# A change to a kernel

A Trainium2 kernel in raw Bass. Each change is traced through the code before it is run; then its result is given, and at the end why.

## The inputs

From the reference program:

~~~python
kernel_name = 'mk_gps_d4_gnn_r16_3df359'
~~~

The reference program's inputs, by name, type and shape:

~~~text
x: float32 [512, 768]
src: int32 [16384]
dst: int32 [16384]
L0_gnn_W1: float32 [768, 6144]
L0_gnn_a_src1: float32 [8, 768]
L0_gnn_a_dst1: float32 [8, 768]
L0_gnn_b1: float32 [6144]
L0_gnn_W2: float32 [6144, 768]
L0_gnn_a_src2: float32 [1, 768]
L0_gnn_a_dst2: float32 [1, 768]
L0_gnn_b2: float32 [768]
L0_mix_ln1_g: float32 [768]
L0_mix_ln1_b: float32 [768]
L0_mix_qkv_w: float32 [768, 2304]
L0_mix_qkv_b: float32 [2304]
L0_mix_w_orf: float32 [12, 64, 384]
L0_mix_proj_w: float32 [768, 768]
L0_mix_proj_b: float32 [768]
L0_mix_ln2_g: float32 [768]
L0_mix_ln2_b: float32 [768]
L0_mix_fc1_w: float32 [768, 3072]
L0_mix_fc1_b: float32 [3072]
L0_mix_fc2_w: float32 [3072, 768]
L0_mix_fc2_b: float32 [768]
L0_ffn_input_ids: int32 [1, 128]
L0_ffn_gate_w: float32 [768, 8]
L0_ffn_gate_bias: float32 [8]
L0_ffn_w1: float32 [8, 768, 192]
L0_ffn_w2: float32 [8, 192, 768]
L0_ffn_w3: float32 [8, 768, 192]
L0_ffn_w1s: float32 [768, 192]
L0_ffn_w2s: float32 [192, 768]
L0_ffn_w3s: float32 [768, 192]
L1_gnn_W1: float32 [768, 768]
L1_gnn_a_src1: float32 [8, 96]
L1_gnn_a_dst1: float32 [8, 96]
L1_gnn_b1: float32 [768]
L1_gnn_W2: float32 [768, 768]
L1_gnn_a_src2: float32 [1, 768]
L1_gnn_a_dst2: float32 [1, 768]
L1_gnn_b2: float32 [768]
L1_mix_ln_gamma: float32 [768]
L1_mix_ln_beta: float32 [768]
L1_mix_w_qkv: float32 [2304, 768]
L1_mix_w_proj: float32 [768, 768]
L1_mix_b_proj: float32 [768]
L1_ffn_fc1_w: float32 [192, 768]
L1_ffn_fc1_b: float32 [192]
L1_ffn_fc2_w: float32 [768, 192]
L1_ffn_fc2_b: float32 [768]
L1_ffn_gate_pair: float32 [6, 2, 768]
L1_ffn_atom_in_w: float32 [5, 192, 768]
L1_ffn_atom_in_b: float32 [5, 192]
L1_ffn_atom_out_w: float32 [5, 768, 192]
L1_ffn_atom_out_b: float32 [5, 768]
L1_ffn_balance_bias: float32 [6, 2]
L2_gnn_W: float32 [768, 768]
L2_gnn_b: float32 [768]
L2_mix_Wq: float32 [768, 768]
L2_mix_bq: float32 [768]
L2_mix_Wk: float32 [768, 768]
L2_mix_bk: float32 [768]
L2_mix_Wv: float32 [768, 768]
L2_mix_bv: float32 [768]
L2_mix_Wo: float32 [768, 768]
L2_mix_bo: float32 [768]
L2_ffn_shared_gate: float32 [768, 1536]
L2_ffn_shared_up: float32 [768, 1536]
L2_ffn_shared_down: float32 [1536, 768]
L2_ffn_routed_gate: float32 [3, 768, 1536]
L2_ffn_routed_up: float32 [3, 768, 1536]
L2_ffn_routed_down: float32 [3, 1536, 768]
L2_ffn_router_w: float32 [768, 3]
L2_ffn_routing_bias: float32 [3]
L3_gnn_W: float32 [768, 768]
L3_gnn_b: float32 [768]
L3_mix_qkv_w: float32 [768, 2304]
L3_mix_qkv_b: float32 [2304]
L3_mix_proj_w: float32 [768, 768]
L3_mix_proj_b: float32 [768]
L3_mix_fc1_w: float32 [768, 3072]
L3_mix_fc1_b: float32 [3072]
L3_mix_fc2_w: float32 [3072, 768]
L3_mix_fc2_b: float32 [768]
L3_mix_ln1_w: float32 [768]
L3_mix_ln1_b: float32 [768]
L3_mix_ln2_w: float32 [768]
L3_mix_ln2_b: float32 [768]
L3_ffn_router_w: float32 [768, 8]
L3_ffn_w1: float32 [8, 768, 192]
L3_ffn_b1: float32 [8, 192]
L3_ffn_w2: float32 [8, 192, 768]
L3_ffn_b2: float32 [8, 768]
~~~

## The kernel

This version passes the check below. Parts that the changes do not touch are left out, as marked.

~~~python
from contextlib import ExitStack, contextmanager
import concourse.bass as bass
import numpy as np
from concourse import mybir
F32 = mybir.dt.float32
F32R = mybir.dt.float32r
BF16 = mybir.dt.bfloat16
I32 = mybir.dt.int32
I16 = mybir.dt.int16
ALU = mybir.AluOpType
ACT = mybir.ActivationFunctionType
AX_X = mybir.AxisListType.X
P = 128
N = 512
D = 768
KC = D // P
NT = N // P
# ... lines 18 to 20 left out
HD = D // HEADS
ORF = 384
GAT = 8
C1 = D // GAT
C2 = C1 + 2
NCLS = 6
# ... lines 27 to 46 left out
V_GATE, V_ROUTE, V_BAL, NVEC = 0, 8, 12, 24
TURNS = dict(mix0=3 + 1 + 8, gnn0=16, ffn0=7, mix1=4, gnn1=2, ffn1=4, gnn2=1, mix2=4, ffn2=24, mix3=4, gnn3=1, mlp3=8, ffn3=6)
WHOLE = ("ffn1", "ffn3")
class Side:
    def __init__(self, eng, name, own, events):
        self.eng, self.name, self.own, self.events = eng, name, own, events
        self.seen, self.i, self.per, self.pending = {}, None, {}, {}
    def due(self, sem, k=1):
        n = self.seen[sem.name] = self.seen.get(sem.name, 0) + k
        return n if self.i is None else self.i * self.per.get(sem.name, 0) + n
# ... lines 57 to 59 left out
    def step(self, ins):
        ins.then_inc(self.own, 1)
        self.eng.wait_ge(self.own, self.due(self.own))
# ... lines 63 to 66 left out
        before, held = dict(self.seen), dict(self.pending)
# ... lines 68 to 78 left out
LOOP_EVENTS = {
    "edges/pe": {"dve_to_pe": 2},
# ... lines 81 to 105 stand in the diff
        "bank_free_by_act0": 1, "bank_free_by_act1": 1, "bank_free_by_act2": 1},
    "experts0/act": {"dve_to_act": 6, "tile_for_act": 6, "bank_free_by_act0": 1, "bank_free_by_act1": 1,
        "bank_free_by_act2": 1, "bank_free_by_act3": 1, "bank_free_by_act4": 1, "bank_free_by_act5": 1},
    "experts0/dve": {"tile_for_dve": 18, "bank_free_by_dve0": 2, "bank_free_by_dve1": 2, "bank_free_by_dve2": 2,
        "bank_free_by_dve3": 2, "bank_free_by_dve4": 2, "bank_free_by_dve5": 2, "act_to_dve": 6,
        "bank_free_by_dve6": 6},
# ... lines 112 to 117 left out
    "attention1/act": {"dve_to_act": 6, "tile_for_act": 2, "bank_free_by_act3": 1, "bank_free_by_act0": 1},
    "gat1/act": {"tile_for_act": 4, "bank_free_by_act2": 1, "bank_free_by_act3": 1, "bank_free_by_act4": 1,
        "bank_free_by_act5": 1},
    "attention1/dve": {"dve_own": 2, "tile_for_dve": 10, "bank_free_by_dve0": 1, "bank_free_by_dve1": 2,
        "bank_free_by_dve2": 1, "bank_free_by_dve3": 1, "bank_free_by_dve4": 2, "bank_free_by_dve5": 1,
        "act_to_dve": 8, "bank_free_by_dve6": 1, "bank_free_by_dve7": 1},
    "gat1/dve": {"dve_own": 22, "tile_for_dve": 4, "bank_free_by_dve0": 1, "bank_free_by_dve1": 1, "act_to_dve": 8,
        "bank_free_by_dve6": 1, "bank_free_by_dve7": 1},
# ... lines 126 to 136 left out
    "attention2/act": {"dve_to_act": 6, "tile_for_act": 2, "bank_free_by_act3": 1, "bank_free_by_act0": 1},
    "experts2/act": {"dve_to_act": 6, "tile_for_act": 6, "bank_free_by_act3": 1, "bank_free_by_act4": 1,
        "bank_free_by_act5": 1, "bank_free_by_act0": 1, "bank_free_by_act1": 1, "bank_free_by_act2": 1},
    "attention3/act": {"dve_to_act": 6, "tile_for_act": 2, "bank_free_by_act3": 1, "bank_free_by_act0": 1},
    "mlp3/act": {"tile_for_act": 6, "act_own": 6},
    "attention2/dve": {"dve_own": 2, "tile_for_dve": 10, "bank_free_by_dve0": 1, "bank_free_by_dve1": 2,
        "bank_free_by_dve2": 1, "bank_free_by_dve3": 1, "bank_free_by_dve4": 2, "bank_free_by_dve5": 1,
        "act_to_dve": 8, "bank_free_by_dve6": 1, "bank_free_by_dve7": 1},
    "experts2/dve": {"tile_for_dve": 13, "bank_free_by_dve0": 2, "bank_free_by_dve1": 2, "bank_free_by_dve2": 2,
        "bank_free_by_dve3": 2, "bank_free_by_dve4": 2, "bank_free_by_dve5": 2, "act_to_dve": 6,
        "bank_free_by_dve6": 1},
    "attention3/dve": {"dve_own": 2, "tile_for_dve": 10, "bank_free_by_dve0": 1, "bank_free_by_dve1": 2,
        "bank_free_by_dve2": 1, "bank_free_by_dve3": 1, "bank_free_by_dve4": 2, "bank_free_by_dve5": 1,
        "act_to_dve": 8, "bank_free_by_dve6": 1, "bank_free_by_dve7": 1},
    "mlp3/dve": {"tile_for_dve": 6, "bank_free_by_dve0": 1, "bank_free_by_dve1": 1, "bank_free_by_dve2": 1,
        "bank_free_by_dve3": 1, "bank_free_by_dve4": 1, "bank_free_by_dve5": 1, "act_to_dve": 6},
}
def build(nc, t, out, only=None, LOOP_EVENTS={}):
    parts = [p for p in TURNS if only is None or p in only]
# ... lines 156 to 163 left out
    with ctx:
        def sb(name, shape, dt=F32, where=ctx):
            return where.enter_context(nc.sbuf_tensor(name, shape, dt))
        def sem(name):
            return ctx.enter_context(nc.semaphore(name))
        raw = sb("raw", [P, 2, 3, KC, P])
        w_hi = sb("w_hi", [P, 2, 3, KC, P], F32R)
        w_lo = sb("w_lo", [P, 2, 3, KC, P], F32R)
        x = sb("x", [P, KC, N])
        acc = sb("acc", [P, KC, N])
        scr = sb("scr", [P, KC, N])
        aux = sb("aux", [P, 4, N])
# ... lines 176 to 181 stand in the diff
        small = sb("small", [P, KC, NSMALL])
        small_hi = sb("small_hi", [P, KC, NSMALL], F32R)
        small_lo = sb("small_lo", [P, KC, NSMALL], F32R)
        vecs = sb("vecs", [P, NVEC])
        counts = sb("counts", [P, NT, N], I16)
        no_edge = sb("no_edge", [P, NT, N], BF16)
        junk = sb("junk", [1, 16])
        ident = sb("ident", [P, P])
        ones = sb("ones", [P, P])
        ones_r = sb("ones_r", [P, P], F32R)
        ones_b = sb("ones_b", [P, 2], BF16)
        nv = sb("nv", [P, 16, NT])
        al = sb("al", [P, 2, NT, GAT])
        with ExitStack() as s:
            e_hi = sb("e_hi", [P, NT, N], F32R, s)
            e_lo = sb("e_lo", [P, NT, N], F32R, s)
# ... lines 198 to 206 left out
        with ExitStack() as s:
            q2 = sb("q2", [P, N], F32, s)
            k2 = sb("k2", [P, N], F32, s)
# ... lines 210 to 215 stand in the diff
            kv = sb("kv", [P, 2, P], F32, s)
# ... lines 217 to 230 left out
                rt = sb("rt", [P, 6, 32], F32, s2)
# ... lines 232 to 237 stand in the diff
        setup_done = sem("setup_done")
        pool_done = sem("pool_done")
        raw_in = [sem(f"raw_in{b}") for b in range(6)]
        w_high, w_split, w_used = sem("w_high"), sem("w_split"), sem("w_used")
        raw_used = sem("raw_used")
        tile_for = {"act": sem("tile_for_act"), "dve": sem("tile_for_dve")}
        bank_free = {r: [sem(f"bank_free_by_{r}{b}") for b in range(8)] for r in ("act", "dve")}
        act_to_dve, act_to_pe = sem("act_to_dve"), sem("act_to_pe")
        dve_to_act, dve_to_pe = sem("dve_to_act"), sem("dve_to_pe")
# ... lines 247 to 252 stand in the diff
        def _(sp):
# ... lines 254 to 270 left out
        def _(pool):
            pool.memset(ident[:, :], 0.0).then_inc(pool_done, 1)
# ... lines 273 to 297 left out
        def _(pe):
            S = Side(pe, "pe", None, LOOP_EVENTS)
            S.pending = {}
            def use(b):
                if S.pending.get(b):
                    reader = S.pending.pop(b)
                    pe.wait_ge(bank_free[reader][b], S.due(bank_free[reader][b]))
            def done(mm, b, reader):
                mm.then_inc(tile_for[reader], 1)
                S.pending[b] = reader
            def blocks(n=1):
                pe.wait_ge(w_split, S.due(w_split, n))
            owed = [0]
            def blocks_used(n=1, last=True):
                if not last:
                    owed[0] += n
                    return
                pe.matmul(ps[0:2, 7, 0:2], ones_b[:, :], ones_b[:, :], start=True, stop=True,
                          skip_group_check=True).then_inc(w_used, n)
            def whole_block(turn, b):
                pe.wait_ge(raw_in[b], turn * 16 + 16)
            def whole_block_used():
                pe.matmul(ps[0:2, 7, 0:2], ones_b[:, :], ones_b[:, :], start=True, stop=True,
                          skip_group_check=True).then_inc(raw_used, 1)
            def first_turn(p):
                return sum(TURNS[q] for q in parts[:parts.index(p)])
            def mm3(o, wh, wl, xh, xl, first, last):
                mm = pe.matmul(o, wh, xh, start=first, stop=False, skip_group_check=True)
                if owed[0]:
                    mm.then_inc(w_used, owed[0])
                    owed[0] = 0
                pe.matmul(o, wh, xl, start=False, stop=False, skip_group_check=True)
                return pe.matmul(o, wl, xh, start=False, stop=last, skip_group_check=True)
            def tile_t(b, g, j, X, reader, chunks=range(KC), c0=0, c1=N, since=None):
                use(b)
                for n, k in enumerate(chunks):
                    if since:
                        pe.wait_ge(dve_to_pe, since[k])
                    mm = mm3(ps[:, b, c0:c1], w_hi[:, g, j, k], w_lo[:, g, j, k], X[0][:, k, c0:c1], X[1][:, k, c0:c1],
                             n == 0, n == len(chunks) - 1)
# ... lines 338 to 344 stand in the diff
                        pe.wait_ge(dve_to_pe, since[2])
                    for j in range(3):
                        use(j)
                    for k in range(KC):
                        pe.wait_ge(dve_to_pe, since[k])
                        for j in range(3):
                            mm = mm3(ps[:, j], w_hi[:, 0, j, k], w_lo[:, 0, j, k], X[0][:, k], X[1][:, k], k == 0, k == KC - 1)
# ... lines 352 to 362 stand in the diff
                    for m in range(NT):
                        use(m)
                    for k in range(KC):
                        pe.wait_ge(dve_to_pe, since[k])
# ... lines 367 to 389 left out
            def graph_t(reader):
                hn = [B[h][:, :, :].rearrange("p k n -> p (k n)").rearrange("p (m d) -> p m d", m=NT) for h in range(2)]
                for j in range(KC):
                    use(j)
                    for m in range(NT):
                        mm = mm3(ps[:, j], hn[0][:, m, j * P:j * P + P], hn[1][:, m, j * P:j * P + P],
                                 e_hi[:, m], e_lo[:, m], m == 0, m == NT - 1)
                    done(mm, j, reader)
# ... lines 398 to 424 left out
            def gat_rows(g):
                if g == 0:
                    bcast(6, "dve")
                else:
                    bcast(2, "act")
                    bcast(3, "act", 1)
            def gat_den():
                use(6)
                for m in range(NT):
                    pe.wait_ge(dve_to_pe, S.due(dve_to_pe))
                    pe.matmul(ps[:, 6], ones_r[:, :], e_hi[:, m], start=m == 0, stop=False, skip_group_check=True)
# ... lines 436 to 441 stand in the diff
                        blocks(2)
                        for m in range(NT):
# ... lines 444 to 448 left out
                            for k in range(KC):
                                if g == m == 0:
                                    pe.wait_ge(dve_to_pe, normed[k])
# ... lines 452 to 527 left out
            def gelu_mlp(X, what):
                with S.loop(what, 4) as i:
                    turn_t(X, "act", normed, last=False)
                    for j in range(KC):
                        S.pending.pop(j)
                    turn_t(H, "dve", chunks_due(), staged=True)
# ... lines 534 to 608 left out
            def unpend():
                for b in list(S.pending):
                    use(b)
            def part(p):
                return p in parts
# ... lines 614 to 617 left out
            pe.wait_ge(loaded, 64)
            norm_twice()
# ... lines 620 to 642 stand in the diff
                graph_t("dve")
            if part("ffn0"):
# ... lines 645 to 831 left out
        def _(act):
# ... lines 833 to 835 left out
            def freed(ins, b):
                ins.then_inc(bank_free["act"][b], 1)
                act.wait_ge(bank_free["act"][b], S.due(bank_free["act"][b]))
            def mark(sem):
                marks[0] = (marks[0] + 1) % 7
                act.activation(junk[:, marks[0]:marks[0] + 1], ones[0:1, 0:1], ACT.Copy).then_inc(sem, 1)
            def load_rows(n):
                if not first_rows[0]:
                    act.wait_ge(rows_free, S.due(rows_free))
                first_rows[0] = False
                n = bass.ds(n, 1)
                act.dma_start(rows[:, :, :], t["rows"][n].rearrange("o a d -> (o a) d").partition_broadcast(P))\
                   .then_inc(rows_in, 16)
            def col(name, n=0):
                c = COL[name] + n
                return cols[:, c:c + 1] if isinstance(c, int) else cols[:, bass.ds(c, 1)]
# ... lines 852 to 908 left out
            def head_output(bias, from_psum=False):
                for s in range(KC + 1):
                    if s < KC:
                        q = 2 * (s % 2)
                        if from_psum:
                            act.wait_ge(tile_for["act"], S.due(tile_for["act"]))
                            src = ps[:, s]
                        else:
                            act.wait_ge(dve_to_act, S.due(dve_to_act))
                            src = scr[:, s]
# ... lines 919 to 924 left out
                            r.then_inc(act_to_dve, 1)
# ... lines 926 to 931 stand in the diff
                       .then_inc(orf_in, 16)
# ... lines 933 to 963 left out
            def gelu_mlp(what, bias, func):
                with S.loop(what, 4) as i:
                    for j in range(KC):
                        act.wait_ge(tile_for["act"], S.due(tile_for["act"]))
                        S.step(act.activation(ps[:, j], ps[:, j], func, bias=col(bias, i * KC + j)))
                        act.copy(H[0][:, j], ps[:, j]).then_inc(act_to_dve, 1)
# ... lines 970 to 978 left out
            def router_exp():
                act.wait_ge(dve_to_act, S.due(dve_to_act))
                act.activation(gate_s[:, 1], gate_s[:, 0], ACT.Exp).then_inc(act_to_dve, 1)
            act.dma_start(src_i[:, :], t["src"]).then_inc(edges_in, 16)
# ... lines 983 to 986 left out
            act.dma_start(vecs[:, :], t["vecs"].partition_broadcast(P)).then_inc(loaded, 16)
            act.wait_ge(loaded, 64)
# ... lines 989 to 1012 stand in the diff
                for m in range(NT):
                    act.copy(bn[:, m], an[:, m]).then_inc(act_to_dve, 1)
                edge_weights()
            if "ffn0" in parts:
                norm(x, acc, A)
                act.wait_ge(dve_to_act, S.due(dve_to_act))
                act.activation(gate_s[:, 2], gate_s[:, 1], ACT.Exp, scale=-1.0).then_inc(act_to_dve, 1)
# ... lines 1020 to 1143 left out
        def _(dve):
# ... lines 1145 to 1148 left out
            def freed(ins, b):
                ins.then_inc(bank_free["dve"][b], 1)
                dve.wait_ge(bank_free["dve"][b], S.due(bank_free["dve"][b]))
            def mark(sem):
                marks[0] = (marks[0] + 1) % 7
                dve.memset(junk[:, 8 + marks[0]:9 + marks[0]], 0.0).then_inc(sem, 1)
            def col(name, n=0):
                c = COL[name] + n
                return cols[:, c:c + 1] if isinstance(c, int) else cols[:, bass.ds(c, 1)]
            def low(X, j, v, beta=None):
                dve.wait_ge(act_to_dve, S.due(act_to_dve))
                if beta:
                    dve.scalar_tensor_tensor(out=X[1][:, j], in0=v, scalar=col(beta, j), in1=X[0][:, j], op0=ALU.add,
                                             op1=ALU.subtract).then_inc(dve_to_pe, 1)
                    return
                dve.tensor_tensor(X[1][:, j], v, X[0][:, j], ALU.subtract).then_inc(dve_to_pe, 1)
# ... lines 1165 to 1222 left out
            def features_n():
                for g in range(2):
                    for m in range(NT):
                        c = slice(384 * g, 384 * g + 384)
                        dve.wait_ge(act_to_dve, S.due(act_to_dve))
                        ins = dve.tensor_tensor(bn[1][:, m, c], sn[:, m, c], bn[0][:, m, c], ALU.subtract)
                return ins
# ... lines 1230 to 1259 left out
            def edge_weights():
                def low_e(m):
                    dve.tensor_tensor(e_lo[:, m], scr[:, m], e_hi[:, m], ALU.subtract).then_inc(dve_to_pe, 1)
                for m in range(NT):
# ... lines 1264 to 1270 left out
                    if m >= 1:
# ... lines 1272 to 1280 stand in the diff
                    if s < KC and not from_psum:
# ... lines 1282 to 1290 left out
                    if s >= 2:
                        j = s - 2
# ... lines 1293 to 1298 stand in the diff
                    c = slice(384 * g, 384 * g + 384)
                    dve.wait_ge(tile_for["dve"], S.due(tile_for["dve"]))
                    freed(dve.tensor_tensor(accn[:, m, c], ps[:, b, 0:384], accn[:, m, c], ALU.add), b)
            def add_t(dst, bias=None):
                for j in range(KC):
                    dve.wait_ge(tile_for["dve"], S.due(tile_for["dve"]))
                    if bias:
                        ins = dve.scalar_tensor_tensor(out=dst[:, j], in0=ps[:, j], scalar=col(bias, j), in1=dst[:, j],
                                                       op0=ALU.add, op1=ALU.add)
                    else:
                        ins = dve.tensor_tensor(dst[:, j], ps[:, j], dst[:, j], ALU.add)
# ... lines 1310 to 1470 left out
            with S.loop("edges", EC // 2) as i:
                for c in range(2):
                    dve.wait_ge(tile_for["dve"], S.due(tile_for["dve"]))
                    for r, f in enumerate((src_f, dst_f)):
                        ins = dve.tensor_scalar(hot[:, c, r], iota[:, :], f[:, bass.ds(i * 2 + c, 1)], None, ALU.is_equal)
                    ins.then_inc(dve_to_pe, 1)
            dve.wait_ge(tile_for["dve"], S.due(tile_for["dve"], 2))
            for m in range(NT):
                dve.tensor_copy(aux[:, m], ps[:, m]).then_inc(bank_free["dve"][m], 1)
                dve.wait_ge(bank_free["dve"][m], S.due(bank_free["dve"][m]))
                dve.tensor_copy(counts[:, m], aux[:, m]).then_inc(dve_to_pe, 1)
# ... lines 1482 to 1488 left out
            if "mix0" in parts:
# ... lines 1490 to 1517 stand in the diff
                    dve.wait_ge(act_to_dve, S.due(act_to_dve))
                    dve.tensor_tensor(bn[1][:, m], accn[:, m], bn[0][:, m], ALU.subtract)
# ... lines 1520 to 1764 left out
def weight_stream(v, parts):
    out = []
    def cols_of(w):
        out.extend(w[:, 384 * g:384 * g + 384] for g in range(w.shape[1] // 384))
# ... lines 1769 to 1783 left out
    if "mix0" in parts:
        w = v["L0_mix_qkv_w"]
        thirds(w[:, 0:D], w[:, D:2 * D], w[:, 2 * D:])
        cols_of(v["L0_mix_proj_w"])
# ... lines 1788 to 1798 stand in the diff
        def packed(j):
# ... lines 1800 to 1815 left out
        cols_of(np.concatenate([padded(w, 256, 1) for w in ups], 1))
# ... lines 1817 to 1857 left out
def lay_out(v, parts):
# ... lines 1859 to 1865 left out
    rows = np.zeros((NROWS, 2, D), np.float32)
    rows[0:8, 0], rows[0:8, 1] = v["L0_gnn_a_src1"], v["L0_gnn_a_dst1"]
    rows[ROW_L0B, 0], rows[ROW_L0B, 1] = v["L0_gnn_a_src2"][0], v["L0_gnn_a_dst2"][0]
    rows[ROW_L1, 0], rows[ROW_L1, 1] = v["L1_gnn_a_src1"].reshape(D), v["L1_gnn_a_dst1"].reshape(D)
    rows[ROW_L1B, 0], rows[ROW_L1B, 1] = v["L1_gnn_a_src2"][0], v["L1_gnn_a_dst2"][0]
    rows[ROW_KV0] = v["L0_mix_qkv_b"].reshape(3, D)[1:]
    rows[ROW_KV2, 0], rows[ROW_KV2, 1] = v["L2_mix_bk"], v["L2_mix_bv"]
    rows[ROW_KV3] = v["L3_mix_qkv_b"].reshape(3, D)[1:]
# ... lines 1874 to 1877 left out
    made = {
        "x": t_layout(v["x"].T),
# ... lines 1880 to 1885 stand in the diff
        "vecs": vecs,
        "orf": v["L0_mix_w_orf"].reshape(3, 4, HD, ORF).transpose(0, 2, 1, 3).reshape(3, HD, 4 * ORF),
# ... lines 1888 to 1895 left out
def kernel(**inputs):
# ... lines 1897 to 1903 stand in the diff
    build(nc, t, out, list(TURNS), LOOP_EVENTS)
    r = run_bass_kernel_spmd(nc, [{k + "_dram": a for k, a in arrays.items()}], core_ids=[0])
    return r.results[0]["out_dram"].transpose(1, 0, 2).reshape(D, N).T
~~~

## The check

Each version is built for the chip and then run in the instruction-level simulator with its race detector on. The run must end, and the outputs must be finite and agree with the reference within bounds. A version can fail by a data race, a semaphore race, a deadlock, NaN or inf, wrong values, a read of memory that it has not written, or a refusal by the build. The simulator fills memory that was never written with NaN and refuses most reads of bytes that still belong to an earlier tile.

## Change 1, to the kernel above

~~~diff
--- before.py
+++ after.py
@@ -81,25 +81,11 @@
     "performer/pe": {"dve_to_pe": 4, "act_to_pe": 4, "bank_free_by_dve7": 4, "w_split": 6, "bank_free_by_dve0": 4,
         "bank_free_by_dve1": 4, "bank_free_by_dve2": 2, "bank_free_by_act3": 8, "bank_free_by_act4": 8,
         "bank_free_by_act5": 8, "bank_free_by_act6": 4},
-    "mlp0/pe": {"dve_to_pe": 6, "bank_free_by_dve4": 1, "bank_free_by_dve5": 1, "bank_free_by_dve0": 1, "bank_free_by_dve1": 1, "bank_free_by_dve2": 1, "bank_free_by_dve3": 1, "w_split": 12},
     "performer/act": {"dve_to_act": 4, "tile_for_act": 28, "orf_in": 16, "bank_free_by_act3": 8,
         "bank_free_by_act4": 8, "bank_free_by_act5": 8, "bank_free_by_act6": 4},
-    "mlp0/act": {"tile_for_act": 6, "act_own": 6},
     "edges/dve": {"tile_for_dve": 2},
     "performer/dve": {"dve_own": 8, "tile_for_dve": 14, "bank_free_by_dve0": 4, "bank_free_by_dve1": 4,
         "bank_free_by_dve2": 2, "act_to_dve": 2, "bank_free_by_dve7": 4},
-    "mlp0/dve": {"tile_for_dve": 6, "bank_free_by_dve0": 1, "bank_free_by_dve1": 1, "bank_free_by_dve2": 1,
-        "bank_free_by_dve3": 1, "bank_free_by_dve4": 1, "bank_free_by_dve5": 1, "act_to_dve": 6},
-    "gat0/pe": {"dve_to_pe": 13, "bank_free_by_dve4": 2, "bank_free_by_dve5": 2, "bank_free_by_dve6": 2,
-        "bank_free_by_dve0": 3, "bank_free_by_dve1": 3, "bank_free_by_dve2": 2, "bank_free_by_dve3": 2,
-        "w_split": 12, "bank_free_by_act3": 2, "bank_free_by_act4": 1, "bank_free_by_act5": 1,
-        "bank_free_by_act0": 2, "bank_free_by_act1": 2, "bank_free_by_act2": 2},
-    "gat0/act": {"dve_to_act": 17, "tile_for_act": 10, "bank_free_by_act3": 2, "bank_free_by_act4": 1,
-        "bank_free_by_act5": 1, "bank_free_by_act0": 2, "bank_free_by_act1": 2, "bank_free_by_act2": 2,
-        "rows_free": 1},
-    "gat0/dve": {"dve_own": 16, "tile_for_dve": 16, "bank_free_by_dve0": 3, "bank_free_by_dve1": 3,
-        "bank_free_by_dve2": 2, "bank_free_by_dve3": 2, "bank_free_by_dve4": 2, "bank_free_by_dve5": 2,
-        "act_to_dve": 27, "bank_free_by_dve6": 2, "rows_in": 16},
     "experts0/pe": {"dve_to_pe": 7, "bank_free_by_dve4": 2, "bank_free_by_dve5": 2, "bank_free_by_dve6": 6,
         "bank_free_by_dve0": 2, "bank_free_by_dve1": 2, "bank_free_by_dve2": 2, "bank_free_by_dve3": 2,
         "w_split": 18, "bank_free_by_act3": 1, "bank_free_by_act4": 1, "bank_free_by_act5": 1,
@@ -176,6 +162,13 @@
         with ExitStack() as s:
             A, B, H = ((sb(f"{n}_hi", [P, KC, N], F32R, s), sb(f"{n}_lo", [P, KC, N], F32R, s)) for n in "ABH")
         exp_02, head_f, exp_1 = ((sb(f"{n}_0", [P, KC, N]), sb(f"{n}_1", [P, KC, N])) for n in ("exp_02", "head_f", "exp_1"))
+        with ExitStack() as s:
+            x_n = sb("x_n", [P, NT, D], F32R, s)
+        w1_ring = sb("w1_ring", [P, 4, D])
+        u_all = sb("u_all", [P, KC, 2 * GAT])
+        u_hi = sb("u_hi", [P, KC, 2 * GAT], F32R)
+        u_lo = sb("u_lo", [P, KC, 2 * GAT], F32R)
+        ident_r = sb("ident_r", [P, P], F32R)
         row = sb("row", [P, N])
         rows = sb("rows", [P, 2, D])
         cols = sb("cols", [P, NCOL])
@@ -210,6 +203,8 @@
             orf = sb("orf", [P, 4, ORF], F32, s)
             k_feat = sb("k_feat", [P, NT, ORF], F32, s)
         with ExitStack() as s:
+            u_rows = sb("u_rows", [P, 2, 2, D], F32, s)
+        with ExitStack() as s:
             k_n = sb("k_n", [P, 2, NT, P], F32, s)
             v_n = sb("v_n", [P, 2, NT, P + 2], F32, s)
             q_t = sb("q_t", [P, 2, N], F32, s)
@@ -232,6 +227,13 @@
         ps = ctx.enter_context(nc.psum_tensor("ps", [P, 8, N], F32))
         scr_n = scr[:, :, :].rearrange("p k n -> p (k n)").rearrange("p (m d) -> p m d", m=NT)
         hidden = exp_1[0]
+        elu_exp = exp_02[1]
+        x_n_lo = A[0][:, :, :].rearrange("p k n -> p (k n)").rearrange("p (m d) -> p m d", m=NT)
+        diag = scr[:, 4:6].rearrange("p a n -> p (a n)").rearrange("p (m c) -> p m c", m=NT)
+        def w1_slot(n):
+            return w1_ring[:, n] if n < 4 else scr_n[:, n - 4]
+        def w1_blocks_at(slot):
+            return [n for n in range(GAT * KC) if 3 * n // 4 == slot]
         head_n = [v[:, :, :].rearrange("p k n -> p (k n)")[:, 0:2 * GAT * C2].rearrange(
             "p (m h c) -> p m h c", m=2, h=GAT) for v in head_f]
         loaded, edges_in, rows_in, orf_in, sel_in = (sem(n) for n in ("loaded", "edges_in", "rows_in", "orf_in", "sel_in"))
@@ -247,6 +249,11 @@
         rows_free, orf_free = sem("rows_free"), sem("orf_free")
         act_own, dve_own = sem("act_own"), sem("dve_own")
         stored = sem("stored")
+        w1_in = [sem(f"w1_in{b}") for b in range(8)]
+        u_rows_in = [sem(f"u_rows_in{b}") for b in range(2)]
+        w1_free, u_high, u_split = sem("w1_free"), sem("u_high"), sem("u_split")
+        nodes_made, diag_made = sem("nodes_made"), sem("diag_made")
+        exps_made, e_raw, e_split = sem("exps_made"), sem("e_raw"), sem("e_split")
         block = ctx.enter_context(nc.Block())
         n_setup = 7
         @block.sync
@@ -338,7 +345,7 @@
                 done(mm, b, reader)
             def chunks_due():
                 return [S.due(dve_to_pe) for k in range(KC)]
-            def turn_t(X, reader, since=None, last=True, staged=False):
+            def turn_t(X, reader, since=None, last=True, staged=False, after=None):
                 if since:
                     blocks(3)
                     if staged:
@@ -352,11 +359,15 @@
                             if k == KC - 1:
                                 done(mm, j, reader)
                     blocks_used(3, False)
+                    if after:
+                        after(2)
                 for g in range(1 if since else 0, 2):
                     for j in range(3):
                         blocks()
                         tile_t(3 * g + j, g, j, X, reader)
                         blocks_used(1, last and g == 1 and j == 2)
+                        if after:
+                            after(3 * g + j)
             def turn_n(X, reader, mid=None, since=None, last=True):
                 if since:
                     blocks(3)
@@ -436,6 +447,97 @@
                     mm = pe.matmul(ps[:, 6], ones_r[:, :], e_lo[:, m], start=False, stop=m == NT - 1,
                                    skip_group_check=True)
                 done(mm, 6, "dve")
+            def attention_terms():
+                pe.wait_ge(u_split, S.due(u_split))
+                use(6)
+                for m in range(NT):
+                    c = slice(m * P, m * P + P)
+                    for k in range(KC):
+                        mm = mm3(ps[:, 6, m * 16:m * 16 + 16], A[0][:, k, c], A[1][:, k, c], u_hi[:, k], u_lo[:, k],
+                                 k == 0, k == KC - 1)
+                done(mm, 6, "dve")
+            def head_row(b, reader, block=0):
+                pe.wait_ge(diag_made, S.due(diag_made))
+                use(b)
+                done(pe.matmul(ps[:, b], ones[:, :], diag[:, :, block * P:block * P + P], start=True, stop=True), b, reader)
+            def head_rows():
+                head_row(6, "act")
+                head_row(7, "act", 1)
+            def x_to_nodes(units):
+                for u in units:
+                    half, w = divmod(u, KC)
+                    use(6 + u % 2)
+                    for c in range(4):
+                        m, j = divmod(4 * w + c, KC)
+                        mm = pe.matmul(ps[:, 6 + u % 2, c * P:c * P + P], A[half][:, j, m * P:m * P + P], ident_r[:, :],
+                                       start=True, stop=True, skip_group_check=True)
+                    done(mm, 6 + u % 2, "act")
+            def head_den():
+                use(7)
+                for m in range(NT):
+                    pe.wait_ge(e_split, S.due(e_split))
+                    pe.matmul(ps[:, 7], ones_r[:, :], e_hi[:, m], start=m == 0, stop=False, skip_group_check=True)
+                    mm = pe.matmul(ps[:, 7], ones_r[:, :], e_lo[:, m], start=False, stop=m == NT - 1,
+                                   skip_group_check=True)
+                done(mm, 7, "dve")
+            def head_graph():
+                for j in range(KC):
+                    use(j)
+                    for m in range(NT):
+                        c = slice(j * P, j * P + P)
+                        mm = mm3(ps[:, j], x_n[:, m, c], x_n_lo[:, m, c], e_hi[:, m], e_lo[:, m], m == 0, m == NT - 1)
+                    done(mm, j, "dve")
+            def given_back_by_dve(banks):
+                for b in banks:
+                    S.pending[b] = "dve"
+            def head_in(first, after):
+                if first:
+                    blocks(3)
+                    for j in range(3):
+                        use(j)
+                    for k in range(KC):
+                        if k >= 3:
+                            use(k)
+                        for j in range(3):
+                            mm = mm3(ps[:, j], w_hi[:, 0, j, k], w_lo[:, 0, j, k], B[0][:, k], B[1][:, k], k == 0, k == KC - 1)
+                            if k == KC - 1:
+                                done(mm, j, "act")
+                    blocks_used(3, False)
+                    after(2)
+                else:
+                    for k in range(KC):
+                        use(k)
+                for g in range(1 if first else 0, 2):
+                    for j in range(3):
+                        blocks()
+                        tile_t(3 * g + j, g, j, B, "act")
+                        blocks_used(1, False)
+                        after(3 * g + j)
+                given_back_by_dve(range(KC))
+            def head_out_last():
+                blocks(3)
+                for m in range(NT):
+                    use(m)
+                for k in range(KC):
+                    if k >= NT:
+                        use(k)
+                    for m in range(NT):
+                        c = slice(m * P, m * P + P)
+                        mm = mm3(ps[:, m, 0:384].rearrange("p (j c) -> p j c", j=3), H[0][:, k, c], H[1][:, k, c],
+                                 w_hi[:, 0, :, k], w_lo[:, 0, :, k], k == 0, k == KC - 1)
+                        if k == KC - 1:
+                            done(mm, m, "dve")
+                blocks_used(3, False)
+                blocks(3)
+                for m in range(NT):
+                    b = (4 + m) % 6
+                    use(b)
+                    c = slice(m * P, m * P + P)
+                    for k in range(KC):
+                        mm = mm3(ps[:, b, 0:384].rearrange("p (j c) -> p j c", j=3), H[0][:, k, c], H[1][:, k, c],
+                                 w_hi[:, 1, :, k], w_lo[:, 1, :, k], k == 0, k == KC - 1)
+                    done(mm, b, "dve")
+                blocks_used(3)
             def linear_attention(X, what):
                 with S.loop(what, 3) as i:
                     for g in range(2):
@@ -620,23 +722,33 @@
             if part("mix0"):
                 turn_t(H, "dve", performer(B, "performer"))
                 norm_of(acc)
-                gelu_mlp(B, "mlp0")
-            if part("gnn0"):
-                turn_n(A, "act", since=normed)
-                gat_rows(0)
-                gat_rows(1)
-                gat_den()
-                graph_t("dve")
-                unpend()
-                with S.loop("gat0", GAT - 1) as i:
-                    head = chunks_due()
-                    turn_n(A, "act", last=False)
-                    pe.wait_ge(dve_to_pe, head[-1])
-                    turn_n(H, "dve", lambda g, m: gat_rows(g) if (g, m) in ((0, 1), (1, 0)) else None)
-                    gat_den()
-                    graph_t("dve")
-                    unpend()
-                turn_n(H, "dve", since=chunks_due())
+                for i in range(3):
+                    turn_t(B, "act", None if i else normed, last=False)
+                    for j in range(KC):
+                        S.pending.pop(j)
+                    turn_t(H, "dve", chunks_due(), staged=True)
+                turn_t(B, "act", last=False, after=lambda f: attention_terms() if f == 0 else
+                       head_row(6, "dve") if f == 2 else head_rows() if f == 5 else None)
+                for j in range(KC):
+                    S.pending.pop(j)
+                turn_t(H, "dve", chunks_due(), last=False, staged=True,
+                       after=lambda f: x_to_nodes(range(4 * f - 12, 4 * f - 8)) if f >= 3 else None)
+                head_den()
+                head_row(6, "dve")
+                pe.wait_ge(nodes_made, S.due(nodes_made))
+                head_graph()
+                head_rows()
+                for h in range(GAT):
+                    head_in(h == 0, lambda f: head_row(6, "dve") if f == 2 and h + 2 < GAT else None)
+                    if h + 1 < GAT:
+                        head_den()
+                        head_graph()
+                    if h + 2 < GAT:
+                        head_rows()
+                    if h + 1 < GAT:
+                        turn_n(H, "dve", last=False)
+                    else:
+                        head_out_last()
                 gat_rows(0)
                 gat_rows(1)
                 gat_den()
@@ -926,6 +1038,68 @@
                     if s >= 1:
                         act.wait_ge(dve_to_act, S.due(dve_to_act))
                         act.activation(H[0][:, s - 1], scr[:, s - 1], ACT.Identity, bias=-1.0).then_inc(act_to_dve, 1)
+            def load_w1(n):
+                act.dma_start(w1_slot(n % 8), t["w1"][n]).then_inc(w1_in[n % 8], 16)
+            def load_u_rows(h):
+                act.dma_start(u_rows[:, h % 2], t["rows"][bass.ds(h, 1)].rearrange("o a d -> (o a) d").partition_broadcast(P))\
+                   .then_inc(u_rows_in[h % 2], 16)
+            def next_w1(slot):
+                for n in w1_blocks_at(slot - 2):
+                    if n + 8 < GAT * KC:
+                        act.wait_ge(w1_free, n + 2)
+                        load_w1(n + 8)
+                    if n % KC == KC - 1 and n // KC + 2 < GAT:
+                        act.wait_ge(w1_free, n + 2)
+                        load_u_rows(n // KC + 2)
+            def gelu_turn(i, slots=True):
+                for j in range(KC):
+                    act.wait_ge(tile_for["act"], S.due(tile_for["act"]))
+                    S.step(act.activation(ps[:, j], ps[:, j], ACT.Gelu_apprx_tanh, bias=col("L0_mix_fc1_b", i * KC + j)))
+                    act.copy(H[0][:, j], ps[:, j]).then_inc(act_to_dve, 1)
+                    if slots:
+                        next_w1(12 * i + j)
+                if slots:
+                    for j in range(KC):
+                        next_w1(12 * i + KC + j)
+            def head_high(m):
+                act.wait_ge(e_raw, S.due(e_raw))
+                act.copy(e_hi[:, m], scr[:, m]).then_inc(exps_made, 1)
+            def head_weights(h):
+                act.wait_ge(tile_for["act"], S.due(tile_for["act"], 2))
+                for m in range(NT):
+                    q = 2 * (m % 2)
+                    e1 = act.activation(aux[:, q], ps[:, 6], ACT.Exp, bias=al[:, 0, m, h:h + 1])
+                    if m == NT - 1:
+                        freed(e1, 6)
+                    e2 = act.activation(aux[:, q + 1], ps[:, 7], ACT.Exp, bias=nv[:, 3, m:m + 1])
+                    if m < NT - 1:
+                        e2.then_inc(exps_made, 1)
+                    else:
+                        freed(e2, 7)
+                    if m >= 1:
+                        head_high(m - 1)
+                head_high(NT - 1)
+            def aggregate_high():
+                for j in range(KC):
+                    act.wait_ge(dve_to_act, S.due(dve_to_act))
+                    act.copy(B[0][:, j], ps[:, j]).then_inc(act_to_dve, 1)
+            def head_elu(h):
+                for s in range(KC + 1):
+                    if s < KC:
+                        b = col("L0_gnn_b1", h * KC + s)
+                        act.wait_ge(tile_for["act"], S.due(tile_for["act"]))
+                        S.step(act.activation(elu_exp[:, s], ps[:, s], ACT.Exp, bias=b))
+                        act.activation(ps[:, s], ps[:, s], ACT.Relu, bias=b).then_inc(act_to_dve, 1)
+                    if s >= 1:
+                        act.wait_ge(dve_to_act, S.due(dve_to_act))
+                        act.activation(H[0][:, s - 1], ps[:, s - 1], ACT.Identity, bias=-1.0).then_inc(act_to_dve, 1)
+            def x_nodes():
+                for u in range(2 * KC):
+                    half, w = divmod(u, KC)
+                    o = x_n[:, :, :].rearrange("p m d -> p (m d)") if half == 0 else A[0][:, :, :].rearrange("p k n -> p (k n)")
+                    act.wait_ge(tile_for["act"], S.due(tile_for["act"]))
+                    freed(act.copy(o[:, w * N:w * N + N], ps[:, 6 + u % 2]), 6 + u % 2)
+                mark(nodes_made)
             def performer(what):
                 with S.loop(what, 3) as i:
                     act.dma_start(orf[0:HD, :, :], t["orf"][bass.ds(i, 1)].rearrange("o c (h r) -> (o c) h r", h=4))\
@@ -989,24 +1163,33 @@
             act.wait_ge(setup_done, n_setup)
             S.step(act.copy(small_hi[:, :, :], small[:, :, :]))
             mark(act_to_dve)
+            act.copy(ident_r[:, :], ident[:, :])
             norm_twice("L0_mix_ln1_b")
             if "mix0" in parts:
                 load_rows(ROW_KV0)
                 performer("performer")
                 norm(acc, scr, B, "L0_mix_ln2_b")
-                gelu_mlp("mlp0", "L0_mix_fc1_b", ACT.Gelu_apprx_tanh)
-            if "gnn0" in parts:
-                load_rows(0)
-                features_n()
-                edge_weights()
-                head_output(lambda j: col("L0_gnn_b1", j))
-                with S.loop("gat0", GAT - 1) as i:
-                    load_rows(i + 1)
-                    act.wait_ge(dve_to_act, S.due(dve_to_act))
-                    features_n()
-                    edge_weights()
-                    head_output(lambda j: col("L0_gnn_b1", i * KC + KC + j))
+                act.wait_ge(w1_free, 1)
+                for h in range(2):
+                    load_u_rows(h)
+                for n in range(8):
+                    load_w1(n)
+                for i in range(3):
+                    gelu_turn(i)
                 load_rows(ROW_L0B)
+                act.wait_ge(w1_free, GAT * KC + 1)
+                act.copy(u_hi[:, :, :], u_all[:, :, :]).then_inc(u_high, 1)
+                gelu_turn(3, False)
+                head_weights(0)
+                x_nodes()
+                aggregate_high()
+                head_weights(1)
+                for h in range(GAT):
+                    head_elu(h)
+                    if h + 1 < GAT:
+                        aggregate_high()
+                    if h + 2 < GAT:
+                        head_weights(h + 2)
                 act.wait_ge(dve_to_act, S.due(dve_to_act))
                 an = acc[:, :, :].rearrange("p k n -> p (k n)").rearrange("p (m d) -> p m d", m=NT)
                 bn = B[0][:, :, :].rearrange("p k n -> p (k n)").rearrange("p (m d) -> p m d", m=NT)
@@ -1272,9 +1455,9 @@
                         low_e(m - 1)
                 dve.wait_ge(act_to_dve, S.due(act_to_dve))
                 low_e(NT - 1)
-            def inverse_sums():
+            def inverse_sums(b=6):
                 dve.wait_ge(tile_for["dve"], S.due(tile_for["dve"]))
-                freed(dve.tensor_scalar(row[:, :], ps[:, 6], 1e-16, None, ALU.add), 6)
+                freed(dve.tensor_scalar(row[:, :], ps[:, b], 1e-16, None, ALU.add), b)
                 S.step(dve.reciprocal(row[:, :], row[:, :]))
             def head_output(from_psum=False):
                 for s in range(KC + 2):
@@ -1293,6 +1476,81 @@
                         dve.wait_ge(act_to_dve, S.due(act_to_dve))
                         dve.scalar_tensor_tensor(out=H[1][:, j], in0=scr[:, j], scalar=-1.0, in1=H[0][:, j], op0=ALU.add,
                                                  op1=ALU.subtract).then_inc(dve_to_pe, 1)
+            def attention_vectors(slot):
+                for n in w1_blocks_at(slot):
+                    h, k = divmod(n, KC)
+                    if k == 0:
+                        dve.wait_ge(u_rows_in[h % 2], (h // 2 + 1) * 16)
+                    dve.wait_ge(w1_in[n % 8], (n // 8 + 1) * 16)
+                    for r in range(2):
+                        ins = dve.tensor_tensor_reduce(flat[:, r * D:r * D + D], w1_slot(n % 8), u_rows[:, h % 2, r], 1.0, 0.0,
+                                                       ALU.mult, ALU.add, u_all[:, k, r * GAT + h:r * GAT + h + 1])
+                        if r == 0:
+                            S.step(ins)
+                    ins.then_inc(w1_free, 1)
+                    dve.wait_ge(w1_free, n + 2)
+            def head_diag(v, block):
+                dve.tensor_tensor(diag[:, :, block * P:block * P + P], ident[:, :].unsqueeze(1).to_broadcast([P, NT, P]),
+                                  v.unsqueeze(2).to_broadcast([P, NT, P]), ALU.mult).then_inc(diag_made, 1)
+            def head_source(h):
+                head_diag(al[:, 0, :, h], 0)
+            def head_rows(h):
+                src, tgt = al[:, 0, :, h], al[:, 1, :, h]
+                most, src_02, total, top, row_1, row_02 = (nv[:, n] for n in range(2, 8))
+                dve.wait_ge(tile_for["dve"], S.due(tile_for["dve"]))
+                dve.memset(junk[:, 15:16], 0.0)
+                for m in range(NT):
+                    ins = dve.tensor_tensor_reduce(aux[:, m], ps[:, 6], no_edge[:, m], 1.0, -3e38, ALU.add, ALU.max,
+                                                   most[:, m:m + 1])
+                freed(ins, 6)
+                S.step(dve.tensor_tensor(total, tgt, most, ALU.add))
+                S.step(dve.scalar_tensor_tensor(out=top, in0=total, scalar=0.2, in1=total, op0=ALU.mult, op1=ALU.max))
+                dve.tensor_scalar(src_02, src, 0.2, None, ALU.mult)
+                dve.tensor_tensor(row_1, tgt, top, ALU.subtract)
+                S.step(dve.scalar_tensor_tensor(out=row_02, in0=tgt, scalar=0.2, in1=top, op0=ALU.mult, op1=ALU.subtract))
+                head_diag(row_1, 0)
+                head_diag(row_02, 1)
+            def head_low(m):
+                if m != NT - 2:
+                    dve.wait_ge(exps_made, S.due(exps_made))
+                dve.tensor_tensor(e_lo[:, m], scr[:, m], e_hi[:, m], ALU.subtract).then_inc(e_split, 1)
+            def head_weights(m):
+                q = 2 * (m % 2)
+                dve.wait_ge(exps_made, S.due(exps_made))
+                S.step(dve.tensor_tensor(aux[:, q], aux[:, q], aux[:, q + 1], ALU.max))
+                dve.scalar_tensor_tensor(out=scr[:, m], in0=aux[:, q], scalar=1.0, in1=counts[:, m], op0=ALU.min,
+                                         op1=ALU.mult).then_inc(e_raw, 1)
+                if m >= 1:
+                    head_low(m - 1)
+            def aggregated():
+                for s in range(KC + 1):
+                    if s < KC:
+                        dve.wait_ge(tile_for["dve"], S.due(tile_for["dve"]))
+                        dve.tensor_tensor(ps[:, s], ps[:, s], row[:, :], ALU.mult).then_inc(dve_to_act, 1)
+                    if s >= 1:
+                        dve.wait_ge(act_to_dve, S.due(act_to_dve))
+                        freed(dve.tensor_tensor(B[1][:, s - 1], ps[:, s - 1], B[0][:, s - 1], ALU.subtract), s - 1)
+            def head_elu(between):
+                for s in range(KC + 1):
+                    if s < KC:
+                        dve.wait_ge(act_to_dve, S.due(act_to_dve))
+                        dve.scalar_tensor_tensor(out=ps[:, s], in0=elu_exp[:, s], scalar=1.0, in1=ps[:, s], op0=ALU.min,
+                                                 op1=ALU.add).then_inc(dve_to_act, 1)
+                    if s >= 1:
+                        dve.wait_ge(act_to_dve, S.due(act_to_dve))
+                        freed(dve.scalar_tensor_tensor(out=H[1][:, s - 1], in0=ps[:, s - 1], scalar=-1.0, in1=H[0][:, s - 1],
+                                                       op0=ALU.add, op1=ALU.subtract), s - 1)
+                    if s == 3:
+                        between()
+            def head_out(h, t):
+                g, m = divmod(t, NT)
+                b = t % 6
+                c = slice(384 * g, 384 * g + 384)
+                dve.wait_ge(tile_for["dve"], S.due(tile_for["dve"]))
+                if h == 0:
+                    freed(dve.tensor_copy(accn[:, m, c], ps[:, b, 0:384]), b)
+                else:
+                    freed(dve.tensor_tensor(accn[:, m, c], ps[:, b, 0:384], accn[:, m, c], ALU.add), b)
             def add_n(g, tiles=range(NT)):
                 for m in tiles:
                     b = (4 * g + m) % 6
@@ -1490,28 +1748,58 @@
                 performer("performer")
                 add_t(acc, "L0_mix_proj_b")
                 norm(acc, scr, B, 1e-5, "L0_mix_ln2_g", "L0_mix_ln2_b")
-                gelu_mlp("mlp0", "L0_mix_fc2_b")
-            if "gnn0" in parts:
-                S.step(dve.memset(acc[:, :, :], 0.0))
-                features_n()
-                terms(sn)
-                target_rows()
-                edge_weights()
-                inverse_sums()
-                head_output()
-                with S.loop("gat0", GAT - 1) as i:
-                    mark(dve_to_act)
-                    features_n()
-                    terms(sn)
-                    add_n(0, (0, 1))
-                    target_rows()
-                    add_n(0, (2, 3))
-                    edge_weights()
-                    add_n(1)
-                    inverse_sums()
-                    head_output()
-                add_n(0)
-                add_n(1)
+                dve.memset(junk[:, 14:15], 0.0).then_inc(w1_free, 1)
+                dve.wait_ge(w1_free, 1)
+                for j in range(KC):
+                    ins = dve.scalar_tensor_tensor(out=x[:, j], in0=acc[:, j], scalar=col("L0_mix_fc2_b", j), in1=x[:, j],
+                                                   op0=ALU.add, op1=ALU.add)
+                S.step(ins)
+                for i in range(3):
+                    for j in range(KC):
+                        low(H, j, ps[:, j])
+                        attention_vectors(12 * i + j)
+                    for j in range(KC):
+                        dve.wait_ge(tile_for["dve"], S.due(tile_for["dve"]))
+                        freed(dve.tensor_tensor(x[:, j], ps[:, j], x[:, j], ALU.add), j)
+                        attention_vectors(12 * i + KC + j)
+                dve.wait_ge(u_high, S.due(u_high))
+                dve.tensor_tensor(u_lo[:, :, :], u_all[:, :, :], u_hi[:, :, :], ALU.subtract).then_inc(u_split, 1)
+                low(H, 0, ps[:, 0])
+                dve.wait_ge(tile_for["dve"], S.due(tile_for["dve"]))
+                for r in range(2):
+                    ins = dve.tensor_copy(al[:, r], ps[:, 6, 0:64].rearrange("p (m r h) -> p m r h", m=NT, r=2)[:, :, r])
+                freed(ins, 6)
+                head_source(0)
+                low(H, 1, ps[:, 1])
+                low(H, 2, ps[:, 2])
+                head_rows(0)
+                for j in range(3, KC):
+                    low(H, j, ps[:, j])
+                for m in range(NT):
+                    head_weights(m)
+                head_low(NT - 1)
+                head_source(1)
+                add_t(x)
+                inverse_sums(7)
+                head_rows(1)
+                aggregated()
+                for m in range(NT):
+                    head_weights(m)
+                head_low(NT - 1)
+                for h in range(GAT):
+                    more = h + 2 < GAT
+                    if more:
+                        head_source(h + 2)
+                    head_elu(lambda: head_rows(h + 2) if more else None)
+                    if h + 1 < GAT:
+                        inverse_sums(7)
+                        aggregated()
+                    for u in range(2 * NT):
+                        if more and u < NT:
+                            head_weights(u)
+                        if more and u == NT:
+                            head_low(NT - 1)
+                        head_out(h, u)
                 mark(dve_to_act)
                 terms(accn)
                 for m in range(NT):
@@ -1788,11 +2076,9 @@
         mlp(v["L0_mix_fc1_w"], v["L0_mix_fc2_w"])
     if "gnn0" in parts:
         w1, w2 = v["L0_gnn_W1"], v["L0_gnn_W2"]
-        cols_of(w1[:, 0:D])
-        for h in range(1, GAT):
+        for h in range(GAT):
             cols_of(w1[:, h * D:h * D + D])
-            cols_of(w2[h * D - D:h * D])
-        cols_of(w2[7 * D:])
+            cols_of(w2[h * D:h * D + D])
     if "ffn0" in parts:
         def wide(w, s):
             return padded(np.concatenate(list(w) + [s], 1), n, 1)
@@ -1880,6 +2166,7 @@
         "src": v["src"].reshape(P, EC),
         "dst": v["dst"].reshape(P, EC),
         "stream": weight_stream(v, parts),
+        "w1": v["L0_gnn_W1"].reshape(KC, P, GAT, D).transpose(2, 0, 1, 3).reshape(GAT * KC, P, D),
         "cols": column_table(v),
         "small": t_layout(small),
         "rows": rows,
@@ -1897,7 +2184,7 @@
     import concourse.bacc as bacc
     from concourse.bass_utils import run_bass_kernel_spmd
     arrays = lay_out({k: np.asarray(a) for k, a in inputs.items()}, list(TURNS))
-    nc = bacc.Bacc("TRN2", target_bir_lowering=False, num_devices=1)
+    nc = bacc.Bacc("TRN2", target_bir_lowering=False, num_devices=1, dynamic_dma_scratch_size=1024)
     t = {k: nc.dram_tensor(k + "_dram", a.shape, mybir.dt.from_np(a.dtype), kind="ExternalInput").ap()
          for k, a in arrays.items()}
     out = nc.dram_tensor("out_dram", (P, KC, N), F32, kind="ExternalOutput").ap()
~~~

### Trace

1. The hunks, in order.
- LOOP_EVENTS loses the mlp0 and gat0 entries.
- SBUF adds `x_n` (a scoped stack, closed before `w1_ring`), `u_all/u_hi/u_lo`, `ident_r`, and the scoped `u_rows`. Views are `elu_exp`, `x_n_lo`, `diag` and `w1_slot`.
- New semaphores: w1_in[8], u_rows_in[2], w1_free, u_high, u_split, nodes_made, diag_made, exps_made, e_raw, e_split.
- PE: `turn_t` gains `after`; new `attention_terms`, `head_row(s)`, `x_to_nodes`, `head_den`, `head_graph`, `head_in`, `head_out_last` use banks 0 to 7. mix0 and gnn0 are unrolled.
- ACT and DVE receive matching helpers.
- The weight stream becomes W1_h, W2_h; a DRAM copy `w1` is added; the DMA scratch becomes 1024.

2. Space. `w1_ring` takes 4*768*4 = 12288 B, the u tensors 3*384 = 1152, `ident_r` 512: 13952 B lasting. The scratch falls from 16 KiB to 1 KiB, giving 15360 B. `u_rows` is 12288 B in a region that e_hi and e_lo (16384 B) already span. Growth is covered.

3. Does `x_n` share bytes with `w1_ring`? Its stack closes first, as A/B/H do under exp_02/head_f/exp_1, and both are 12288 B. `x_n` is written by `x_nodes`, after ACT passed `act.wait_ge(w1_free, GAT * KC + 1)` = 49. DVE's last block n=47 brings w1_free to 1+48 = 49. All reads are over.

4. w1 loading. Block n is used at slot 3n//4: n=0,1 at 0, n=24 at 18, n=47 at 35. ACT reloads n+8 after `w1_free >= n+2`, at slot 3n//4+2. Block 8 is issued at slot 2 and needed at 6; block 47 is issued at slot 31 and needed at 35. u_rows for head 2 goes after n=5 (slot 5) and is needed at n=12 (slot 9), with threshold 32. Each slot has its own semaphore, with one DMA in flight. scr slots are loaded only after `w1_free` 1, which DVE raises after the norm.

5. The result of the reduce is u_all[:, k, r*8+h]. The `w1` transpose gives W1[kP+p, hD+d], matching. `attention_terms` writes column m*16+r*8+h, and DVE reads "(m r h)". u_lo precedes u_split. `flat` is defined in omitted lines and not judged.

6. Can the fourth MLP turn deadlock? After f=0 PE waits u_split, which needs only turns 0 to 2. DVE: low 0, al copy, `head_source(0)` (diag_made 1). PE f=2 waits 1. DVE: low 1, 2, then head_rows(0), diag_made 2 and 3. PE's f=5 waits 2 and 3. ACT's gelu tiles 0 to 2 are already out. No cycle.

7. exps_made per head. ACT: m=0 gives 1; m=1 gives 2, high(0) 3; m=2 gives 4, high(1) 5; m=3 frees bank 7 instead, high(2) 6; high(3) 7. DVE waits 1, 2, 3 (low 0), 4, 5 (low 1), 6 (weights 3), none for low 2, 7 for low 3. At 6, high(2) and the earlier e2 of m=3 have finished, since `freed` waited. aux pair 0 is rewritten at m=2 after high(0) waited e_raw 1. Sound.

8. Tile order to DVE after the turn: PE gives add_t's six, den (7), source row (6), graph six. DVE takes `add_t(x)`, `inverse_sums(7)`, `head_rows(1)`, `aggregated()`. In head 0 PE gives source row 2, den 1, graph 1, then eight output tiles; DVE takes head_rows(2) at s==3, inverse, aggregated, head_out eight times. Head 7 gives only eight tiles. They match. ACT's side: six gelu, two rows, twelve units, two rows, then six per head and two per later rows, also matching.

9. `turn_n(H, "dve", last=False)` has no dve_to_pe wait. Is H ready? DVE's last write of H[1] chunk s carries bank_free s, and `given_back_by_dve` marks all six pending. `head_graph` calls use(j) for 0 to 5 first, so all chunks are in. Head 7 has no graph, but head_out_last uses 0 to 3 before k=0, then 4 and 5 at their k. Its second half uses banks 4, 5, 0, 1, as `b = t % 6` does.

10. Is B ready in head_in? `aggregated` frees bank s-1 on the B[1] write. Head 0 uses 0 to 2, then k from 3. For later heads turn_n's banks 0 to 5 already passed those frees. B is rewritten only after graph tiles, issued behind the earlier head_in.

11. e_hi is rewritten for head h+2 after aggregate_high(h+1), behind all six graph tiles. diag block 0 is rewritten after the source row tile or after exps; block 1 likewise. nv 3 is rewritten in head_elu, after ACT has left head_weights(h+1). `x_nodes` overwrites A[0] from unit 6 on, whose tile follows units 0 to 5 in PE order; the Trainium skill, in its TensorE page, says matmuls complete in program order. elu_exp (A_lo) comes later still.

12. Bank 7 and the dummy matmul of `blocks_used`. Every turn while bank 7 holds a row or sum has last=False; the owed count goes to the next mm3. The only dummy is at the end of head_out_last, with the bank read long before. Per the skill's PSUM page, sequential groups in bank 6 with their own start are harmless, as none is reopened.

13. Same-engine reads on DVE: total, top and row_02 go through S.step; row_1 was issued before row_02. scr reads in head_low follow ACT's answer. In-place PSUM steps alternate by semaphore. GpSimd touches none. Narrow PSUM writes do not occur.

14. Weights: W1_0, W2_0 ... W2_7 match head_in, turn_n; 16 turns fit gnn0=16. Head 0 copies into accn, replacing the memset. ROW_L0B waits the performer's rows_free only.

15. One remainder: bank 7 ends pending "dve", where the old unpend cleared it before gat0. Whether a later loop tolerates this is in omitted lines, as is ident's setup after its memset. No printed line turns these into a fault.

16. Weighing: no certain fault is found. The riskiest new access is PE reading H without dve_to_pe, closed by `use(j)` in head_graph over banks freed on H[1]. The forecast is a pass, with doubt on the leftover pending bank and unseen helpers.

Verdict before the run: it passes the check (chance of passing: 72 in 100).

### Result

The version passed the check. It also gave the right result on a Trainium2 chip.

## Why change 1 passed

A near version failed with a data race:

~~~text
RaceCondition: Single-core race (core 0)
READ(aux) without proper synchronization with prior op WRITE(aux) which is Activation instruction #330, but this READ is only synchronized with Activation instructions through #329.
Prior Instruction I-13187 : ACT Activation out=[dt.float32@aux_set+1024:[[2048, 128], [1, 512]]] in=[dt.float32@ps_set+3072:[[4096, 128], [1, 512]], dt.float32@al_set+25:[[64, 128], [1, 1]], 1, 0] func=ActivationFunctionType.Exp  update:S[bank_free_by_act6]++1
[cut]
~~~

From that version to this one:

~~~diff
--- before.py
+++ after.py
@@ -1512,12 +1512,10 @@
                 head_diag(row_02, 1)
             def head_low(m):
-                dve.wait_ge(exps_made, S.due(exps_made))
+                if m != NT - 2:
+                    dve.wait_ge(exps_made, S.due(exps_made))
                 dve.tensor_tensor(e_lo[:, m], scr[:, m], e_hi[:, m], ALU.subtract).then_inc(e_split, 1)
             def head_weights(m):
                 q = 2 * (m % 2)
-                if m < NT - 1:
-                    dve.wait_ge(exps_made, S.due(exps_made))
-                else:
-                    dve.wait_ge(bank_free["act"][7], S.due(bank_free["act"][7]))
+                dve.wait_ge(exps_made, S.due(exps_made))
                 S.step(dve.tensor_tensor(aux[:, q], aux[:, q], aux[:, q + 1], ALU.max))
                 dve.scalar_tensor_tensor(out=scr[:, m], in0=aux[:, q], scalar=1.0, in1=counts[:, m], op0=ALU.min,
~~~

The delicate place is DVE `head_weights(3)`, which must see both exponentials of the last source tile. ACT gives that e1 and e2 to `bank_free_by_act6` and `bank_free_by_act7`, not to `exps_made`. DVE's sixth wait on `exps_made` per head is met only by `head_high(2)`. ACT issues that after `freed(e1, 6)` and `freed(e2, 7)` have waited for both. `head_high(2)` needs only the third `e_raw`, already sent, so no cycle forms. `if m != NT - 2` keeps seven waits for seven increments.

The near version waited on `bank_free["act"][7]` with DVE's own count. Head 0 asks for one increment. `x_nodes` then frees bank 7 six more times (odd u of twelve), which DVE never counts, so head 1's target of two is already met. The message fits: `al_set+25` is m=3, h=1, and `aux_set+1024` is aux[:, 2]. The prior write is that e1, updating `bank_free_by_act6`. DVE is ordered only through #329, likely `head_high(1)`, the copy before it, whose increment `head_low(1)` waited for.

The deciding rule is from the code: a count proves one producer's work only if the waiter counts every increment of that semaphore up to that work's own or a later one that covers it, as `head_high(2)`'s does here. The message confirms the missing order.

The trace in hindsight. The forecast was right. Step 7 decided it: its count 1 to 7 and "since `freed` waited" name the very order that the near version lost. It did not ask about the extra bank 7 frees in `x_nodes`, which matter to a DVE wait only in the near version.

Step 12 is false in "The only dummy is at the end of head_out_last": `turn_t(H, "dve", chunks_due(), staged=True)` in MLP turns 0 to 2 keeps last=True and issues one each, three more, while bank 7 holds no row or sum.

Step 16 ranked H without dve_to_pe as riskiest; that access is closed, but the near run points to aux. Steps 5 and 15 left `flat`, the leftover pending bank and `ident` to unprinted lines; the pass settles them for this build.

To carry over. When a handoff reuses a bank-free semaphore as proof of data, list every increment of it, including other helpers on the same bank, and check that the waiting engine's own count includes them all up to the one it waits for.
